# A change to a kernel

A Trainium2 kernel in raw Bass. Each change is traced through the code before it is run; then its result is given, and at the end why.

## The inputs

From the reference program:

~~~python
kernel_name = 'mk_hybrid_d1_jaxref_r8_982b76'
~~~

The reference program's inputs, by name, type and shape:

~~~text
L0_attn_a_x: float32 [4, 512, 128]
L0_attn_a_Wq: float32 [128, 128]
L0_attn_a_bq: float32 [128]
L0_attn_a_Wk: float32 [128, 128]
L0_attn_a_bk: float32 [128]
L0_attn_a_Wv: float32 [128, 128]
L0_attn_a_bv: float32 [128]
L0_attn_a_Wo: float32 [128, 128]
L0_attn_a_bo: float32 [128]
L0_attn_b_norm_g: float32 [128]
L0_attn_b_norm_b: float32 [128]
L0_attn_b_Wconcept: float32 [128, 128]
L0_attn_b_bconcept: float32 [128]
L0_attn_b_Wcg: float32 [128, 128]
L0_attn_b_bcg: float32 [128]
L0_attn_b_Wfg: float32 [64, 128]
L0_attn_b_bfg: float32 [64]
L0_attn_b_Wtg: float32 [1, 128]
L0_attn_b_btg: float32 [1]
L0_attn_b_Wband: float32 [4, 128]
L0_attn_b_bband: float32 [4]
L0_attn_b_Wsp: float32 [128, 128]
L0_attn_b_freq_importance: float32 [64]
L0_attn_b_log_decay: float32 [64]
L0_attn_b_frequencies: float32 [64]
L0_attn_b_dt: float32 [64]
L0_attn_b_Wgate: float32 [128, 128]
L0_attn_b_bgate: float32 [128]
L0_attn_b_Wfs: float32 [128, 128]
L0_attn_b_output_scale: float32 [1]
L0_attn_b_norm2_g: float32 [128]
L0_attn_b_norm2_b: float32 [128]
L0_attn_b_W1: float32 [512, 128]
L0_attn_b_b1: float32 [512]
L0_attn_b_W2: float32 [128, 512]
L0_attn_b_b2: float32 [128]
L0_ffn_W1: float32 [8, 512, 128]
L0_ffn_W2: float32 [8, 128, 512]
L0_ffn_Wr: float32 [8, 128]
~~~

## The kernel

This version passes the check below. Parts that the changes do not touch are left out, as marked.

~~~python
import math
from contextlib import ExitStack
import concourse.bass as bass
import numpy as np
from concourse import mybir
ALU = mybir.AluOpType
ACT = mybir.ActivationFunctionType
AX = mybir.AxisListType
F32 = mybir.dt.float32
BF16 = mybir.dt.bfloat16
I32 = mybir.dt.int32
U32 = mybir.dt.uint32
P = 128
B, S, D = 4, 512, 128
NT = B * S // P
TPB = S // P
# ... lines 17 to 45 left out
    def __init__(self, engine, semaphore, base=0):
        self.engine, self.semaphore, self.count, self.base = engine, semaphore, 0, base
# ... lines 48 to 56 left out
def phase_semaphores(nc, ctx, tag):
# ... lines 58 to 61 left out
    def sem(name):
        made.append(nc.alloc_semaphore(f"{tag}_{name}"))
# ... lines 64 to 66 left out
def bc(ap, n, at):
    shape = list(ap.shape)
    return ap.unsqueeze(at).to_broadcast(shape[:at] + [n] + shape[at:])
# ... lines 70 to 74 left out
def over_slot_tiles(engine, step, steps=NSLOT + 3, begin=0):
# ... lines 76 to 82 left out
class Router:
    def __init__(self, nc, ctx, c, mw, pads, xs_dram, s_weights):
        def sb(name, shape, dt=F32):
            return ctx.enter_context(nc.sbuf_tensor(f"r_{name}", shape, dt))
# ... lines 87 to 100 left out
        self.before = sb("before", [P, NT + 1, NE], BF16)
# ... lines 102 to 169 left out
    def highest(self, dve, g, src, k):
# ... lines 171 to 173 left out
        ch.link(dve.tensor_tensor(work, src[:, ts, :], bc(top, NE, 2), ALU.is_equal))
        ch.link(dve.tensor_tensor(work, work, bc(self.c["falling"][:, :], GT, 1), ALU.mult))
    def first_of(self, dve, g, k):
# ... lines 177 to 179 left out
        ch.link(dve.tensor_tensor(self.oh[:, k, ts, :], work, bc(first, NE, 2), ALU.is_equal))
    def choice(self, dve, g, part):
# ... lines 182 to 187 left out
        elif part == 1:
# ... lines 189 to 191 left out
        elif part == 2:
# ... lines 193 to 215 left out
    def slots(self, dve, g):
        ch, ts = self.chain, slice(g * GT, (g + 1) * GT)
        dve.wait_ge(self.s_rank, g + 1)
        ch.link(dve.tensor_tensor(self.pos[:, ts, :], self.rank_sums(g).rearrange("p (t e) -> p t e", e=NE),
                                  bc(self.c["region"][:, :], GT, 1), ALU.add))
# ... lines 221 to 225 left out
    def plan(self, dve, s):
# ... lines 227 to 244 left out
        ch.link(dve.tensor_tensor(passed, bc(self.tiles_upto[:, :], n, 1), bc(place, NE, 2), ALU.is_le))
        ch.did(dve.tensor_reduce(eid, passed, AX.X, ALU.add))
        ch.link(dve.tensor_tensor(passed_tiles, passed, bc(change[:, :], n, 1), ALU.mult))
# ... lines 248 to 291 left out
    def transposes(self, pe, g):
# ... lines 293 to 295 left out
        for t in range(GT):
            mm = pe.transpose(self.bank_t(g)[:, t * P:(t + 1) * P], self.rows[:, 0, GT * g + t, 0:D],
                              self.c["ident"][:, :])
# ... lines 299 to 348 left out
class Experts:
    SHAPES = {"xg": ([P, 4, ROW], F32), "xgT": ([P, 2, P], F32), "w1": ([P, 2, DFF], F32), "hT": ([P, 2, DFF], F32),
              "y": ([P, 4, D], F32), "target": ([P, 4], F32), "targeti": ([P, 4], U32), "ytok": ([P, 2, NT, D], F32)}
    def __init__(self, ps, x, c, mw, router, xs_dram, ys_dram, s_weights):
        self.ps, self.x, self.c, self.mw, self.router = ps, x, c, mw, router
        self.xs_dram, self.ys_dram, self.s_weights = xs_dram, ys_dram, s_weights
    def begin(self, sem, buffers, staged):
# ... lines 356 to 370 left out
        self.s_res = [[sem(f"results_loaded{k}_{g}") for g in range(NG)] for k in range(2)]
# ... lines 372 to 374 left out
    def psX(self):
        return self.ps[:, 0, 0:P]
    def psH(self, u):
        return self.ps[:, 2 + u % 2, :]
    def psY(self, u):
        return self.ps[:, 6 + u % 2, 0:D]
# ... lines 381 to 422 left out
    def tensor(self, pe, i, u):
        j = i
        if active(j):
# ... lines 426 to 430 left out
            pe.transpose(self.psX(), self.xg[:, u, 0:D], self.c["ident"][:, :]).then_inc(self.s_x, 1)
# ... lines 432 to 494 left out
def last_experts(nc, experts, out):
    with ExitStack() as ctx:
# ... lines 497 to 502 left out
        def _(dve):
# ... lines 504 to 506 left out
        def _(act):
# ... lines 508 to 511 left out
        def _(pe):
            over_slot_tiles(pe, lambda i, u: experts.tensor(pe, i, u))
        @block.sync
        def _(sp):
# ... lines 516 to 519 left out
        def _(pool):
# ... lines 521 to 532 left out
def attention(nc, ps, x, x_rows, c, consts, att, parts_dram, router, turns, experts, store, load_moe_weights, load_ssm_weights):
    with ExitStack() as ctx:
        def sb(name, shape, dt=F32):
            return ctx.enter_context(nc.sbuf_tensor(f"at_{name}", shape, dt))
# ... lines 537 to 571 left out
        s_pr, s_rot, s_v = sem("projected"), sem("rotated"), sem("values")
# ... lines 573 to 580 left out
        bankA = lambda k: ps[:, k % 3, :]
        bankB = lambda k: ps[:, 3 + k % 3, :]
        bankO, bankM = ps[:, 6, :], ps[:, 7, :]
        tail_bank = lambda b, r: ps[:, 4 + r % 2, :] if b == B - 1 else bankM
        router_bank = lambda g: bankM if g < NG - 2 else ps[:, 1, :]
# ... lines 586 to 603 left out
        PLACE = {(h, k): (n, S * bank + col) for n, ch in enumerate(B_CHUNKS) for h, k, bank, col in ch}
# ... lines 605 to 627 left out
        def _(pe):
            def transposed(b):
# ... lines 630 to 632 left out
                for t in range(TPB):
                    mm = pe.transpose(ps[:, b % 2, t * P:(t + 1) * P], xn[:, b % 2, t, :], c["ident"][:, :])
                mm.then_inc(s_t, 1)
            def project(b):
                pe.wait_ge(s_xc, b + 1)
                for m in range(4):
                    if b:
                        pe.wait_ge(s_rot, 4 * (b - 1) + m + 1)
                    pe.matmul(ps[:, 2 + m, :], w["wqk"][:, m * P:(m + 1) * P], xnT[:, b % 2, :],
                              start=True, stop=True).then_inc(s_pr, 1)
                if b >= 2:
                    pe.wait_ge(s_v, b - 1)
                for t in range(TPB):
                    mm = pe.matmul(ps[:, 6 + b % 2, t * P:(t + 1) * P], xnT[:, b % 2, t * P:(t + 1) * P],
                                   w["wv"][:, :], start=True, stop=True)
                mm.then_inc(s_pr, 1)
            def a_chunk(u, k):
                n, slot = NA * u + k, u % SLOTS
                if k == 0:
                    pe.wait_ge(s_hat[slot], 96 * (u // SLOTS + 1))
                if n >= 3:
                    pe.wait_ge(s_ar, n - 2)
                for h, t, col in A_CHUNKS[k]:
                    pe.matmul(bankA(n)[:, col:col + (t + 1) * P], hatq[0:MROW, slot, h, t * P:(t + 1) * P],
                              hatk[0:MROW, slot, h, 0:(t + 1) * P], start=True, stop=True)
                    mm = pe.matmul(bankA(n)[:, col + t * P:col + (t + 1) * P], c["ident_bf"][:, :],
                                   c["mask_q_bf"][:, :], start=False, stop=True, skip_group_check=True)
                mm.then_inc(s_a, 1)
            def b_chunk(u, k):
                n, slot = NB_ * u + k, u % SLOTS
                if k == 0:
                    pe.wait_ge(s_md, 16 * (u + 1))
                if n >= 3:
                    pe.wait_ge(s_e, n - 2)
                for h, t, bank, col in B_CHUNKS[k // 2]:
                    if bank == k % 2:
                        mm = pe.matmul(bankB(n)[:, col:col + WIDTH[t]], hatk[0:KROWS, slot, h, t * P:(t + 1) * P],
                                       hatq[0:KROWS, slot, h, t * P:S], start=True, stop=True)
                mm.then_inc(s_b, 1)
            def pv(u, t):
                b, g = u // GROUPS, u % GROUPS
                pe.wait_ge(s_e, NB_ * u + (8 if t < 2 else 10))
                pe.wait_ge(s_causal, 4 * u + t + 1)
                if t == 0:
                    if u:
                        pe.wait_ge(s_oc, u)
                    if g == 0:
                        pe.wait_ge(s_vx, b + 1)
                for h in range(HG):
                    chunk, col = PLACE[h, t]
                    mm = pe.matmul(bankO[32 * h:32 * h + 32, t * P:S], vext[:, t, HG * g + h, :],
                                   pt[:, u % 2, chunk, col:col + WIDTH[t]],
                                   start=(t == 0), stop=(t == TPB - 1), skip_group_check=True)
                if t == TPB - 1:
                    mm.then_inc(s_pv, 1)
            def max_rows(u):
                pe.wait_ge(s_mh, 2 * (u + 1))
                if u:
                    bank_m_read(("rows", u - 1))
                out = bankM.bitcast(BF16)
                for t in range(TPB):
                    mm = pe.transpose(out[0:2 * HG, t * P:(t + 1) * P],
                                      mh[:, t, :, :].rearrange("p i h -> p (i h)"), c["ident_bf"][:, :])
                mm.then_inc(s_mt, 1)
            def bank_m_read(use):
                what, n = use
                pe.wait_ge(*{"rows": (s_mc, n + 1), "tail": (s_tc, n + 1), "transposes": (router.s_tc, n + 1),
                             "logits": (router.s_lgc, n + 1), "ranks": (router.s_slot, n + 1)}[what])
            def tail(b, r):
                last, dst = b == B - 1, tail_bank(b, r)
                if r == 0:
                    pe.wait_ge(s_oc, GROUPS * (b + 1))
                if (b or r) and (not last or r >= 4):
                    pe.wait_ge(s_tc, 6 * b + r)
                elif r >= 2:
                    pe.wait_ge(s_tc, 6 * b + r - 1)
                if r == 5 and b == 0:
                    pe.wait_ge(s_wo, 32)
                for t in range(TPB):
                    to = dst[:, t * P:(t + 1) * P]
                    if r < 4:
                        mm = pe.transpose(to, oT(GROUPS * b + t)[:, r * P:(r + 1) * P], c["ident"][:, :])
                    elif r == 4:
                        mm = pe.transpose(to, on[:, t, :], c["ident"][:, :])
                    else:
                        mm = pe.matmul(to, onT[:, t * P:(t + 1) * P], w["wo"][:, :], start=True, stop=True)
                mm.then_inc(s_tt, 1)
# ... lines 720 to 725 stand in the diff
            for b in range(B):
# ... lines 727 to 732 stand in the diff
                for k in range(NA):
# ... lines 734 to 739 stand in the diff
            pe.wait_ge(s_rot, 4 * B)
            pe.wait_ge(s_ones, 16)
            used = ("rows", 0)
            for u in range(UNITS):
                for j in range(NA):
                    k = j // 2
                    if u + 2 < UNITS:
                        a_chunk(u + 2, j)
                    if j < NB_:
                        b_chunk(u, j)
                    if u and j in (2, 4, 6, 8):
                        pv(u - 1, k - 1)
                    if j == 4 and u + 1 < UNITS:
                        bank_m_read(used)
                        max_rows(u + 1)
                        used = ("rows", u + 1)
                    if j % 2 and (u, k) in TAIL:
                        bank_m_read(used)
                        b, r = TAIL[u, k]
                        tail(b, r)
                        used = ("tail", 6 * b + r)
                    if j % 2 and (u, k) in ROUTE_PE:
                        bank_m_read(used)
                        used = ROUTE_PE[u, k]
                        route(*used)
            def expert(i):
                experts.tensor(pe, i, i % 4)
            for t in range(TPB):
                pv(UNITS - 1, t)
            tail(B - 1, 0)
            tail(B - 1, 1)
            router.transposes(pe, 2)
            tail(B - 1, 2)
            tail(B - 1, 3)
            expert(0)
            router.logits(pe, 2)
            tail(B - 1, 4)
            expert(1)
            tail(B - 1, 5)
            expert(2)
            expert(3)
            router.ranks(pe, 2)
            expert(4)
            router.totals(pe, 1)
            expert(5)
            pe.wait_ge(router.s_off, 4)
            router.transposes(pe, 3)
            expert(6)
            router.logits(pe, 3)
            expert(7)
            expert(8)
            expert(9)
            router.ranks(pe, 3)
            expert(10)
            router.totals(pe, 2)
            over_slot_tiles(pe, lambda i, u: experts.tensor(pe, i, u), begin=11)
        @block.vector
        def _(dve):
            ch = Chain(dve, s_chain)
            def moments(b):
                dve.wait_ge(s_x[b], 16)
                for t in range(b * TPB, (b + 1) * TPB):
                    ch.did(dve.bn_stats(stats[:, t, :], x[:, t, :]))
                ch.settle()
                for t in range(b * TPB, (b + 1) * TPB):
                    dve.bn_aggr(mv[:, t, :], stats[:, t, :]).then_inc(s_mv, 1)
            def normalize(b):
                ts = slice(b * TPB, (b + 1) * TPB)
                dve.wait_ge(s_std, b + 1)
                ch.link(dve.reciprocal(rstd[:, ts], std[:, ts]))
                if b >= 2:
                    dve.wait_ge(s_t, b - 1)
                for t in range(TPB):
                    n = b * TPB + t
                    dve.tensor_scalar(xn[:, b % 2, t, :], x[:, n, :], mv[:, n, 0:1], rstd[:, n:n + 1],
                                      ALU.subtract, ALU.mult).then_inc(s_xn, 1)
            def rotate(b):
                for m in range(4):
                    dve.wait_ge(s_pr, 5 * b + m + 1)
                    if m % 2 == 0 and b:
                        dve.wait_ge(s_full, 2 * (b - 1) + m // 2 + 1)
                    dve.scalar_tensor_tensor(rot[:, m // 2, m % 2, :], ps[:, 2 + m, :], w["qk_bias"][:, m:m + 1],
                                             w["rotary"][:, m, :], ALU.add, ALU.mult).then_inc(s_rot, 1)
            def values(b):
                dve.wait_ge(s_pr, 5 * b + 5)
                dve.tensor_tensor(vall[:, b * TPB:(b + 1) * TPB, :],
                                  ps[:, 6 + b % 2, :].rearrange("p (t d) -> p t d", d=D),
                                  bc(w["bv"][:, :], TPB, 1), ALU.add).then_inc(s_v, 1)
# ... lines 828 to 835 left out
            def constants_bf():
# ... lines 837 to 840 left out
                for k in ("ident", "mask_q"):
                    dve.tensor_copy(c[k + "_bf"][:, :], c[k][:, :]).then_inc(s_bf, 1)
            def a_max(u, k):
# ... lines 844 to 848 left out
                h, t, _ = chunk[0]
# ... lines 850 to 863 left out
            def tail(b, r):
                bank = tail_bank(b, r)
                dve.wait_ge(s_tt, 6 * b + r + 1)
                if r < 4:
                    o = bank.rearrange("p (h c) -> p h c", c=32)
# ... lines 869 to 874 left out
                    dve.tensor_tensor(on[:, r, :].rearrange("p (h d) -> p h d", d=DH), o[:, :, 0:DH],
                                      bc(rden[:, :], DH, 2), ALU.mult).then_inc(s_tc, 1)
                elif r == 4:
                    dve.tensor_copy(onT[:, :], bank).then_inc(s_tc, 1)
                else:
                    dve.wait_ge(s_bo, b + 1)
                    xb = x[:, b * TPB:(b + 1) * TPB, :]
                    dve.tensor_tensor(xb, bank.rearrange("p (t d) -> p t d", d=D), xb, ALU.add).then_inc(s_tc, 1)
# ... lines 883 to 963 left out
        def _(act):
# ... lines 965 to 971 left out
            def copy_xnT(b):
# ... lines 973 to 975 left out
                act.activation(xnT[:, b % 2, :], ps[:, b % 2, :], ACT.Copy).then_inc(s_xc, 1)
# ... lines 977 to 996 left out
            def place_values(b):
                if b:
                    act.wait_ge(s_pv, GROUPS * b)
                else:
                    act.wait_ge(s_fill, 2)
                    act.wait_ge(s_v, B)
# ... lines 1003 to 1080 left out
        def _(pool):
            def sums(b):
                for k in range(2):
                    pool.wait_ge(s_rot, 4 * b + 2 * k + 2)
# ... lines 1085 to 1106 left out
            for b in range(B):
                xb = x[:, b * TPB:(b + 1) * TPB, :]
                pool.tensor_tensor(xb, xb, bc(w["bo"][:, :], TPB, 1), ALU.add).then_inc(s_bo, 1)
# ... lines 1110 to 1163 left out
        def _(sp):
# ... lines 1165 to 1167 left out
            def load_hats(u):
                b, g, slot = u // GROUPS, u % GROUPS, u % SLOTS
                of = lambda k, p: parts_dram[b, k, p].rearrange("(d h) t -> d h t", h=NH)[:, HG * g:HG * (g + 1), :]
                for i in range(3):
                    rows = slice(3 * i * DH, 3 * (i + 1) * DH)
                    sp.dma_start(hatq[rows, slot, :, :], bc(of(0, i), 3, 0)).then_inc(s_hat[slot], 16)
# ... lines 1174 to 1180 left out
            sp.dma_start(c["ident"][:, :], consts["ident"]).then_inc(s_ident, 16)
            for b in range(1, B):
                load_x(b)
            for k, v in consts.items():
                if k != "ident":
# ... lines 1186 to 1191 left out
            sp.dma_start(hatk[MROW:KROWS, :, :, :].rearrange("p s h t -> p (s h) t"),
                         bc(c["one_rows"][:, :], SLOTS * HG, 1)).then_inc(s_ones, 16)
# ... lines 1194 to 1265 left out
class Turns:
    EARLY = ("dt_row", "freq_row", "steps", "bias_rows", "fi_row", "fi_col", "log_decay")
    def __init__(self, nc, ctx, c, dram):
        def sb(name, shape, dt=F32):
            return ctx.enter_context(nc.sbuf_tensor(f"tu_{name}", shape, dt))
# ... lines 1271 to 1289 left out
    def angles(self, pool, part, temp, rows3):
# ... lines 1291 to 1316 left out
        elif part == 1:
# ... lines 1318 to 1320 left out
        elif part == 2:
            step = bc(self.w["steps"][:, :], NF, 2)
            across = lambda k: bc(row(k), TPB + 1, 1)
# ... lines 1324 to 1328 left out
        elif part == 3:
# ... lines 1330 to 1335 left out
        else:
            full, head, rest = self.w["bias_rows"][:, :], rows3[0], rows3[1]
            pick = lambda k: self.c["ident"][0:3, k:k + 1]
# ... lines 1339 to 1368 left out
def ssm(nc, ps, x, c, w, weights_loaded, tables_loaded, router, turns):
    with ExitStack() as ctx:
        def sb(name, shape, dt=F32):
            return ctx.enter_context(nc.sbuf_tensor(f"sm_{name}", shape, dt))
# ... lines 1373 to 1424 left out
        bankT = ps[:, 0, :]
        bankS = lambda i: ps[:, 1 + i % 3, 0:TOK]
        bankV = lambda b: ps[:, 4 + b % 2, :]
        bankB, bankW = ps[:, 6, :], ps[:, 7, :]
        bankK = lambda q: ps[:, (4, 6, 7, 5)[q], :]
        bankX = ps[:, 0, 0:256]
        bankU = lambda q, k: ps[:, 2 * (q % 2) + k, :]
        bankY = lambda b: ps[:, 4 + b, :]
        bankP = lambda b: ps[:, b % 2, :]
        bankH = lambda f: ps[:, 4 + f, :]
        bankL, bankO = ps[:, 2, :], ps[:, 3, :]
        router.begin(sem, x, lambda g: ps[:, 0, :], lambda g: ps[:, 1, :], lambda s: ps[:, 2, :])
# ... lines 1437 to 1441 left out
        def _(dve):
# ... lines 1443 to 1461 left out
            def turn_back(b):
# ... lines 1463 to 1467 left out
                for k, m in enumerate((m1, m2)):
                    dve.tensor_tensor(m, u, bc(fgcs[:, b % 2, k, :, :], 2, 2), ALU.mult).then_inc(s_m, 1)
# ... lines 1470 to 1478 left out
            def kernel_of(p):
                dve.wait_ge(s_pt, p + 1)
                by = bankW.rearrange("p (j h n) -> p j h n", j=TPB, h=2)
                for h in range(2):
                    b = 2 * p + h
                    dve.tensor_tensor(kk[:, :, b, :], by[:, :, h, :], bc(tg[:, tiles(b)], NF, 2),
# ... lines 1485 to 1516 left out
            def multiply(q):
# ... lines 1518 to 1522 left out
                twice = lambda a: bc(a.rearrange("p (b n) -> p b n", b=B), 2, 2)
# ... lines 1524 to 1633 left out
        def _(sp):
# ... lines 1635 to 1638 left out
        def _(pool):
# ... lines 1640 to 1665 left out
            def bias_x(b):
                pool.wait_ge(s_xh, TPB * (b + 1))
                xb = x[:, tiles(b), :]
                pool.tensor_tensor(xb, xb, bc(w["b2"][:, :], TPB, 1), ALU.add).then_inc(s_xb, 1)
# ... lines 1670 to 1713 left out
        def _(act):
# ... lines 1715 to 1751 left out
            for k in range(2):
                act.activation(chan[:, k, 0:S - 1], ps[:, k, 1:S], ACT.Copy).then_inc(s_cc, 1)
                act.activation(chan[:, k, S - 1:S], ps[:, 2, k * P:k * P + 1], ACT.Copy).then_inc(s_cc, 1)
# ... lines 1755 to 1771 left out
        def _(pe):
            pe.wait_ge(weights_loaded, 16 * (len(w) - 1))
            def transposed(b):
# ... lines 1775 to 1777 left out
                for t in range(TPB):
                    mm = pe.transpose(bankT[:, t * P:(t + 1) * P], xh[:, b % 2, t, :], c["ident"][:, :])
# ... lines 1780 to 1800 left out
            def powers(p):
# ... lines 1802 to 1804 left out
                for j in range(TPB):
                    mm = pe.transpose(bankW[:, j * P:(j + 1) * P], pw[:, j * P:(j + 1) * P], c["ident"][:, :])
# ... lines 1807 to 1815 left out
            def kernel_spectrum(q):
                n = LANES // 2
                if q < NQ - 1:
                    re, im = FOLDS[q]
                    pe.wait_ge(s_fk, (2, 6, 8)[q])
                    _, mm = pair(bankK(q)[:, 0:n], bankK(q)[:, n:2 * n], lambda k: table(3 * q + k), fk[:, re, :], fk[:, im, :])
# ... lines 1822 to 1858 left out
            def turns_by_channel():
                pe.wait_ge(s_mul, 4 * NQ)
                for k in range(2):
                    for j in range(TPB):
                        pe.transpose(ps[:, k, j * P:(j + 1) * P],
                                     trig[:, j, 2 * k:2 * k + 2, :].rearrange("p k n -> p (k n)"), c["ident"][:, :])
                    mm = pe.transpose(ps[:, 2, k * P:(k + 1) * P],
                                      trig[:, TPB, 2 * k:2 * k + 2, :].rearrange("p k n -> p (k n)"), c["ident"][:, :])
# ... lines 1867 to 1908 left out
            def transposed2(b):
# ... lines 1910 to 1912 left out
                for t in range(TPB):
                    mm = pe.transpose(bankL[:, t * P:(t + 1) * P], xh2[:, b * TPB + t, :], c["ident"][:, :])
# ... lines 1915 to 1960 left out
def constants():
# ... lines 1962 to 1964 left out
    return {
        "ident": np.eye(P, dtype=f),
# ... lines 1967 to 1977 left out
def place_constants(nc, ctx, dram):
    c = {k: ctx.enter_context(nc.sbuf_tensor(f"c_{k}", list(v.shape), F32)) for k, v in dram.items()}
    for name, shape, dt in (("eps", [P, 1], F32), ("minus_half", [P, 2, TPB], F32), ("one", [P, NE], F32),
                            ("ones_bf", [P, P], BF16), ("before_bf", [P, P], BF16), ("ident_bf", [P, P], BF16),
# ... lines 1982 to 2080 left out
def whole(nc, x_dram, out_dram, pads, consts, att, ssm_w, moe_w):
    whole_of = lambda t: t[tuple([slice(None)] * len(t.shape))]
    with ExitStack() as ctx:
        ps = ctx.enter_context(nc.psum_tensor("ps", [P, 8, S], F32))
# ... lines 2085 to 2109 left out
        experts = Experts(ps, x, c, mw, router, xs, ys, s_mw)
# ... lines 2111 to 2120 left out
        attention(nc, ps, x, x_rows, c, consts, att, parts, router, turns, experts, store, load_moe_weights, load_ssm_weights)
        ssm(nc, ps, x, c, sw, s_sw, s_tab, router, turns)
        last_experts(nc, experts, out_rows)
def kernel(**inputs):
# ... lines 2125 to 2129 left out
    for g, members in groups.items():
        aps[g] = {}
        for k, a in members.items():
            arrays[f"{g}_{k}_dram"] = a
            aps[g][k] = nc.dram_tensor(f"{g}_{k}_dram", a.shape, F32, kind="ExternalInput").ap()
# ... lines 2135 to 2142 left out
~~~

## The check

Each version is built for the chip and then run in the instruction-level simulator with its race detector on. The run must end, and the outputs must be finite and agree with the reference within bounds. A version can fail by a data race, a semaphore race, a deadlock, NaN or inf, wrong values, a read of memory that it has not written, or a refusal by the build. The simulator fills memory that was never written with NaN and refuses most reads of bytes that still belong to an earlier tile. The race detector takes semaphore waits and drains, with what follows from them, as order. Queue order serves between TensorE's matmuls and transposes, except in the row-tile case below; on another engine it does not order a compute instruction's write after an earlier compute instruction's read, whatever the distance. It also counts as data races, when nothing orders them, two engines on one PSUM bank and 32-partition quadrant, reads included; two matmuls from different row tiles of one tiling mode into one bank and quadrant; and two Pool instructions in which different Q7 cores both read or both write the same 16 partitions, the cores being counted from each operand's start partition. A wait on an engine's compute instruction covers its earlier compute instructions. Most reads of SBUF or PSUM bytes last written under another tensor's name are refused, padding included.

## Change 1, to the kernel above

~~~diff
--- before.py
+++ after.py
@@ -720,6 +720,10 @@
             def route(what, group):
                 {"transposes": router.transposes, "logits": router.logits, "ranks": router.ranks,
                  "totals": router.totals}[what](pe, group)
+            def unread(bank, n):
+                for _ in range(n):
+                    pe.matmul(ps[:, bank, :].rearrange("p (k n) -> p k n", n=P), c["ident"][:, :], bc(c["ident"][:, :], TPB, 1),
+                              start=True, stop=True)
             pe.wait_ge(s_ident, 16)
             transposed(0)
             pe.wait_ge(s_wqkv, 16 * len(WQKV))
@@ -727,6 +731,11 @@
                 if b + 1 < B:
                     transposed(b + 1)
                 project(b)
+                if b == 0:
+                    unread(7, 6)
+                if b == 1:
+                    pe.wait_ge(s_v, 1)
+                    unread(6, 6)
             pe.wait_ge(s_xc, B)
             pe.wait_ge(s_bf, 3)
             for u in range(2):
@@ -734,6 +743,12 @@
                     if (u, k) == (0, 2):
                         pe.wait_ge(s_rot, 4 * (B - 1) + 1)
                     a_chunk(u, k)
+                    if (u, k) == (0, 2):
+                        pe.wait_ge(s_rot, 4 * B)
+                        unread(5, 5)
+                    elif (u, k) != (1, 10):
+                        pe.matmul(ps[:, 5, :].rearrange("p (k n) -> p k n", n=P), c["ident_bf"][:, :],
+                                  bc(c["ident_bf"][:, :], TPB, 1), start=True, stop=True)
                     if (u, k) == (1, 1):
                         pe.wait_ge(s_v, B)
                         max_rows(0)
~~~

### Trace

1. The diff, hunk by hunk.
- Hunk 1 adds `unread(bank, n)`: n fp32 matmuls, stationary `c["ident"]` [128,128], moving `c["ident"]` broadcast to [128,4,128], into all 512 columns of `ps[:, bank, :]`, with no semaphore.
- Hunk 2 calls `unread(7, 6)` after `project(0)`. After `project(1)` it adds a wait for `s_v` >= 1 and `unread(6, 6)`.
- Hunk 3, in the prelude over `a_chunk(u, k)`, adds at (0,2) a wait for `s_rot` >= 4*B = 16 and `unread(5, 5)`. At every other (u, k) except (1,10) it adds one bf16 matmul of `ident_bf` into bank 5.

2. Operands of `unread`. TensorE reads SBUF and writes PSUM, and the output is 4*128 = 512 fp32 = 2 KiB, exactly one bank. Output shape [128,4,128] equals moving shape [128,4,128]. Dim 0 of each operand steps one row, and the broadcast step of 0 is in a later dim. `pe.wait_ge(s_ident, 16)` precedes all three calls, so the fp32 identity has landed. The bf16 form runs after `pe.wait_ge(s_bf, 3)`, the same wait that serves `ident_bf` inside `a_chunk`. These operands are sound.

3. Accumulation state. Each new matmul has start=True, so it clears its own bank's bits and overwrites. Is a group open in banks 5, 6 or 7 at those points? `project` issues only start and stop pairs, and the `start=False` matmul of `a_chunk` goes to banks 0, 1, 2 through `bankA(n)`. No open group is disturbed.

4. Bank 7 at b = 0. `project(0)` writes banks 2..5 and 6 + 0 = 6. The printed reader of bank 7 in this phase is `values(1)`, behind `dve.wait_ge(s_pr, 5 * b + 5)` = 10, which `project(1)` supplies. The six matmuls come before `project(1)` in the PE queue, and matmuls complete in program order. The wait for 10 therefore covers them, and `project(1)` rewrites bank 7 before it is read.

5. Bank 6 at b = 1. `values(0)` reads it and raises `s_v` to 1. The added wait for 1 stands before `unread(6, 6)`. `project(2)` rewrites bank 6 before `s_pr` reaches 15, the value on which `values(2)` waits. Could the earlier wait hang? `values(0)` needs `s_pr` >= 5, reached in `project(0)`. In the passing code the next user of this value is `project(2)`, after `transposed(3)`. Could DVE need that transpose first? The largest wait of `normalize` on transposes is `s_t` >= 2 at b = 3, already met by `transposed(0)` and `transposed(1)`. No printed line forms a cycle.

6. Bank 5, who uses it. `project(b)` with m = 3 writes `ps[:, 2 + 3, :]`. `rotate(b)` with m = 3 reads that bank on DVE and raises `s_rot` to 4b + 4. For b = 3 that is 16. The later user is `bankB(2)` in the main loop, after `pe.wait_ge(s_rot, 4 * B)`.

7. From (0,2) onward. The added wait for 16 precedes `unread(5, 5)`, so the read of `rotate(3)`, m = 3, is over. The bf16 matmuls at (0,3) up to (1,9) follow in the PE queue, and no printed engine reads bank 5 until `b_chunk(0, 2)` has overwritten it. Raising the wait from 13 to 16 needs only the rest of `rotate(3)`: its `s_pr` values 17..19 come from `project(3)`, already issued, and its `s_full` wait is 6 at m = 2, from batch 2. That closes without a hang.

8. The first trips. At (0,0) the conditional is evaluated: it is not (0,2), and `(u, k) != (1, 10)` is true, so a matmul writes bank 5. The same happens at (0,1). Both precede the wait for 16. What has PE observed by then? `project(3)` waited, at m = 3, for `s_rot` >= 4*2 + 3 + 1 = 12, which is the last read of `rotate(2)`. `s_xc` >= 4 covers ACT's copies, which precede `project(3)` and say nothing of its results. `a_chunk(0, 0)` waits for `s_hat[0]` >= 96, the loads of `parts_dram[0, ...]` from batch 0. `n >= 3` is false for n = 0, 1, 2, so no `s_ar` wait exists yet.

9. Does another wait reach `rotate(3)` indirectly? `s_bf` >= 3 covers whatever DVE issued before `constants_bf`; where that call stands among the rotations is in left-out lines. The order on the SP queue before `load_hats(0)` is left out too. The printed code does place `pe.wait_ge(s_rot, 4 * (B - 1) + 1)` at (0,2), exactly where bank 2, the bank of `rotate(3)` m = 0, is first reused. If `s_bf` or `s_hat` already covered all of `rotate(3)`, that wait would have no purpose. This suggests, without proving, that DVE may still be in `rotate(3)` at (0,0) and (0,1).

10. Consequence. The bank 5 write at (0,0) is then unordered with DVE's read of `ps[:, 5, :]`. The Trainium skill's PSUM page states that a TensorE write and a VectorE access in one bank and quadrant at once are a collision, with no arbitration. The identity could also replace the projected k half. The detector reports the missing order before values are compared.

11. Bank 7 again at (1,1). The added matmul for that step goes to bank 5, while `max_rows(0)` writes bank 7 after `s_v` >= B. The two are independent. (1,10) adds nothing.

12. Weighing. Hunk 2 and the trips from (0,2) on are closed by their waits. The bank 5 writes at (0,0) and (0,1) stand before the wait that frees that bank, and no printed line orders them. The forecast is a data race on PSUM bank 5 against `rotate(3)`, m = 3, with the reservation that the unprinted DVE or SP order may cover it.

Verdict before the run: it fails with a data race (chance of passing: 36 in 100).

### Result

The version failed with a data race.

~~~text
PsumBankConflict: PSUM bank conflict (core 0): DVE READ(ps) and the earlier PE WRITE(ps) both use PSUM bank 5, partitions 0-31, and nothing orders them: the earlier instruction is PE instruction #66 and engine DVE is only synchronized with PE instructions through #56.
Prior Instruction I-147 :  PE Matmult out=[dt.float32@ps_set+2560:[[4096, 128], [1, 512]]] in=[dt.bfloat16@c_ident_bf_set:[[128, 128], [0, 4], [1, 128]], dt.bfloat16@c_ident_bf_set:[[128, 128], [1, 128]]] start_tensor_calc=True stop_tensor_calc=True tile_size=(128, 128) tile_position=(0, 0) 
Current Instruction I-3678 : DVE TensorScalarPtr wait:S[at_projected]>=19 out=[dt.float32@store_set+3584:[[10240, 128], [1, 512]]] in=[dt.float32@ps_set+2560:[[4096, 128], [1, 512]], dt.float32@at_w_qk_bias_set+3:[[4, 128], [1, 1]], dt.float32@at_w_rotary_set+1536:[[2048, 128], [1, 512]]] op0=AluOpType.add reverse0=False op1=AluOpType.mult reverse1=False apply_transpose=False is_tensor_scalar_addr=False is_scalar_tensor_tensor=True is_tensor_tensor_scan=False negate_second_output=False  update:S[at_rotated]++1
~~~

## Trying a fix

Steps 8 to 10 found this fault. PE #66, the bf16 matmul at `ps_set+2560` (bank 5), is likely the trip (0,0); the DVE read waiting for `at_projected` >= 19 is `rotate(3)`, m = 3. DVE is synchronized only through #56. Trip (0,1) shares the fault.

~~~diff
--- before.py
+++ after.py
@@ -747,7 +747,8 @@
                         pe.wait_ge(s_rot, 4 * B)
                         unread(5, 5)
-                    elif (u, k) != (1, 10):
-                        pe.matmul(ps[:, 5, :].rearrange("p (k n) -> p k n", n=P), c["ident_bf"][:, :],
-                                  bc(c["ident_bf"][:, :], TPB, 1), start=True, stop=True)
+                    elif u or 2 < k:
+                        if (u, k) != (1, 10):
+                            pe.matmul(ps[:, 5, :].rearrange("p (k n) -> p k n", n=P), c["ident_bf"][:, :],
+                                      bc(c["ident_bf"][:, :], TPB, 1), start=True, stop=True)
                     if (u, k) == (1, 1):
                         pe.wait_ge(s_v, B)
~~~

Only trips (0,0) and (0,1) lose their matmul. Every remaining write of bank 5 follows the wait for `s_rot` >= 16, hence the read of `rotate(3)`, m = 3. That wait should not hang: DVE reached this read synchronized only through PE #56, ahead of the writes of the trips. No semaphore count moves. A left-out user of banks 5 to 7 remains a small risk. Chance of passing: 90 in 100.

The patched version passed the check.

The run confirms that the patch cures the fault; the patched version was not run on a chip. It gives up the fillers at (0,0) and (0,1). Banks 0 and 1, in front of their own `a_chunk` and behind `pe.wait_ge(s_xc, B)`, look like another place, untested. "likely the trip (0,0)" is false: the count gives (0,1). "Every remaining write of bank 5" holds for the added ones; `project` writes it earlier.

## Why change 1 failed

The rule is in the check and in the Trainium skill's PSUM page: two engines on one bank and quadrant must be ordered; here the added write by PE has no wait that covers DVE's last read.

Before the change, the only printed writes of bank 5 before the main loop were those of `project`, each behind its `s_rot` wait except the first, at b = 0, which has no earlier `rotate` to wait for. The next user stood behind `pe.wait_ge(s_rot, 4 * B)`.

Counting PE matmuls and transposes from 1, the four `transposed` calls, the four `project` calls and the twelve `unread` matmuls end at #60. Each entry of a chunk adds two, so the added matmul of (0,0) has an odd number and that of (0,1) an even one. The reported write is therefore the (0,1) trip, and (0,0) has the same gap.

A chip would be exposed too. Overlap raises `PSUM_COLLISION` and returns wrong data to readers, and an earlier write would hand DVE the identity instead of the projection (not run).

The trace in hindsight. The forecast was right, and by the right cause. Step 8 decided it, and its reasoning holds. Step 9 rested on left-out lines for `s_bf` and the `s_hat` loads, inferring from the placement of the (0,2) wait that they do not cover `rotate(3)`. The message settles that doubt: nothing orders the pair. The wrong values mentioned in step 10 were not seen in a run. The patched version keeps `unread(7, 6)`, `unread(6, 6)` and `unread(5, 5)` and passes, which agrees with steps 4, 5 and 7, though no run tested these calls alone.

To carry over. When filler or dummy matmuls are added to a loop with a special trip that waits for a bank, evaluate the condition for the trips before that one and name the last reader of the bank. An existing wait placed for the reuse of a neighbouring bank is a good hint that the earlier trips have no such order.
